# A change to a kernel

A Trainium2 kernel in raw Bass. Each change is traced through the code before it is run; then its result is given, and at the end why.

## The inputs

From the reference program:

~~~python
kernel_name = 'mk_perceiver_d2_seqx_r4_6875f8'
~~~

The reference program's inputs, by name, type and shape:

~~~text
x: float32 [2, 256, 256]
ctx_1024: float32 [2, 4096, 256]
L0_xattn_Wq: float32 [256, 512]
L0_xattn_Wk: float32 [256, 512]
L0_xattn_Wv: float32 [256, 512]
L0_xattn_Wo: float32 [512, 256]
L0_xattn_bo: float32 [256]
L0_attn_wq: float32 [256, 256]
L0_attn_wk: float32 [256, 256]
L0_attn_wv: float32 [256, 256]
L0_attn_wgq: float32 [256, 128]
L0_attn_wgk: float32 [256, 128]
L0_attn_wgv: float32 [256, 128]
L0_attn_r_out_w: float32 [128, 256]
L0_attn_gate_local_w: float32 [16, 16]
L0_attn_gate_remote_w: float32 [16, 16]
L0_attn_w_out: float32 [256, 256]
L0_ffn_gate_w: float32 [256, 8]
L0_ffn_w1: float32 [8, 256, 1024]
L0_ffn_b1: float32 [8, 1024]
L0_ffn_w2: float32 [8, 1024, 256]
L0_ffn_b2: float32 [8, 256]
L1_xattn_wq: float32 [256, 256]
L1_xattn_bq: float32 [256]
L1_xattn_wk: float32 [256, 256]
L1_xattn_bk: float32 [256]
L1_xattn_wv: float32 [256, 256]
L1_xattn_bv: float32 [256]
L1_xattn_wo: float32 [256, 256]
L1_xattn_bo: float32 [256]
L1_attn_w: float32 [256]
L1_attn_u: float32 [256]
L1_attn_mix_k: float32 [256]
L1_attn_mix_v: float32 [256]
L1_attn_mix_r: float32 [256]
L1_attn_Wk: float32 [256, 256]
L1_attn_Wv: float32 [256, 256]
L1_attn_Wr: float32 [256, 256]
L1_attn_Wo: float32 [256, 256]
L1_ffn_Wr: float32 [8, 256]
L1_ffn_W1: float32 [8, 256, 1024]
L1_ffn_W2: float32 [8, 1024, 256]
~~~

## The kernel

This version passes the check below. Parts that the changes do not touch are left out, as marked.

~~~python
import numpy as np
import concourse.bass as bass
from concourse import mybir
from contextlib import ExitStack
F32 = mybir.dt.float32
F32R = mybir.dt.float32r
U32 = mybir.dt.uint32
ALU = mybir.AluOpType
ACT = mybir.ActivationFunctionType
AX = mybir.AxisListType
B, S, D = 2, 256, 256
TOK = B * S
TT = TOK // 128
CTX = 4096
CHUNK = 512
NCH = CTX // CHUNK
KT = CHUNK // 128
EPS = 1e-5
NEG = -1e30
BLOCK_ENGINES = 4
class Cross:
    def __init__(self, layer, heads, dim):
        self.layer, self.heads, self.dim = layer, heads, dim
        self.hid = heads * dim
        self.tiles = self.hid // 128
        self.hpt = heads // self.tiles
        self.groups = self.hid // 64
        self.hpg = heads // self.groups
        self.scale = float(dim) ** -0.5
        self.units = self.groups * (1 if self.hpg == 1 else KT)
        self.upg = self.units // self.groups
X0 = Cross(0, 8, 64)
X1 = Cross(1, 16, 16)
def perceiver(nc, ins, out, upto=6):
    ctx = ExitStack()
    with ctx:
        def sb(name, shape, dt=F32):
            return ctx.enter_context(nc.sbuf_tensor(name, shape, dt))
        def sem(name):
            return ctx.enter_context(nc.semaphore(name))
# ... lines 41 to 48 left out
        q_hi = sb("q_hi", [128, 16, S], F32R)
# ... lines 50 to 53 left out
        c_hi = sb("c_hi", [128, 2, CHUNK], F32R)
        c_lo = sb("c_lo", [128, 2, CHUNK], F32R)
        k_max = [sb(f"k_max{i}", [128, CHUNK], F32R) for i in range(2)]
        w_split = sb("w_split", [128, 4, 1024], F32R)
        wk_hi, wk_lo, wv_hi, wv_lo = (w_split[:, n, :].rearrange("p (f n) -> p f n", f=2) for n in range(4))
# ... lines 59 to 61 left out
        V = sb("V", [128, KT, 512])
        P = sb("P", [128, 4, 1024])
# ... lines 64 to 71 left out
        bank = [ctx.enter_context(nc.psum_tensor(f"bank{i}", [128, 512], F32)) for i in (0, 1)]
        score = [ctx.enter_context(nc.psum_tensor(f"score{i}", [128, 1024], F32)) for i in range(2)]
        bank += [ctx.enter_context(nc.psum_tensor(f"bank{i}", [128, 512], F32)) for i in (6, 7)]
# ... lines 75 to 79 left out
        def phase(name, keys):
            return {k: sem(f"{name}_{k}") for k in keys.split()}
        CA = {c.layer: phase(f"ca{c.layer}", "w w0 whl qp q wo wop op res bias" + (" wT wTc pad" if c.layer else "")) for c in (X0, X1)}
        class Phase:
            def __init__(self, sems, base):
                self.sems, self.base = sems, base
            def __getitem__(self, key):
                return self.sems[key]
            def n(self, key, count):
                return count + self.base[key]
        ACC_AHEAD = 3 * KT
        def max_counts(c, b):
            return dict(qh=c.heads, qhh=2 * c.groups, ql=c.heads, ctx=16 * NCH, tr=2 * NCH, ch=2 * NCH, cl=2 * NCH,
                        kp=c.tiles * NCH, kev=c.tiles * NCH, s=c.heads * NCH, red=c.heads * NCH,
                        m=1, mt=1, mr=1, md=16)
        def att_counts(c, b):
            own = dict(z=1, acc=8 * KT * NCH, osb=0) if c.layer == 0 else dict(z=1 - b, acc=0, osb=2)
            return dict(ctx=16 * NCH, tr=2 * NCH, ch=2 * NCH, cl=2 * NCH, vp=KT * NCH, v=KT * NCH, khi=c.groups * NCH,
                        kl=c.groups * NCH, s=c.units * NCH,
                        p=c.units * NCH, pfree=4 + c.units * NCH, d=1, rd=1, o=4, **own)
# ... lines 100 to 103 left out
        def once(name, looped, rest=""):
            sems = {k: sem(f"{name}_{k}") for k in (*looped, *rest.split())}
            for k, e in looped.items():
                ahead[e].append(sems[k])
            return Phase(sems, {k: int(k in looped) for k in sems})
        def signal_ahead(eng, name):
            for s in ahead[name]:
                eng.sem_inc(s, 1)
        def runs(name, counts):
            sems, base, made = {k: sem(f"{name}_{k}") for k in counts(X0, 0)}, {k: 1 for k in counts(X0, 0)}, {}
            for k in sems:
                ahead[signals[k]].append(sems[k])
            for c in (X0, X1):
                for b in range(B):
                    credit = {"s": c.hpt} if name == "max" else {"s": c.upg, "acc": ACC_AHEAD if c.layer == 0 else 0}
                    made[c.layer, b] = Phase(sems, {k: n + credit.get(k, 0) for k, n in base.items()})
                    for k, total in counts(c, b).items():
                        base[k] += total + credit.get(k, 0)
            return made
        ln_counts = dict(var=1, std=1, xn=TT, tr=1, xT=2)
        ln_sems = {k: sem(f"ln_{k}") for k in ln_counts}
        LN = [Phase(ln_sems, {k: n * total for k, total in ln_counts.items()}) for n in range(6)]
        MAXP, ATT = runs("max", max_counts), runs("att", att_counts)
        block = ctx.enter_context(nc.Block())
        def stage_end(eng, n):
            eng.drain().then_inc(stage_done, 1)
            eng.wait_ge(stage_done, BLOCK_ENGINES * n)
        def hidden_of(c, g):
            return g // 2, 64 * (g % 2)
# ... lines 133 to 141 left out
        Vp = V[:, :, :].rearrange("p a (h d) -> p a h d", h=16)
        def bc(ap, axis, n):
            new = ap.unsqueeze(axis)
            shape = list(new.shape)
            shape[axis] = n
            return new.broadcast_to(shape)
        NHL, NHG, HD, LAT = 16, 8, 16, 64
        GRP = S // LAT
# ... lines 150 to 181 left out
        def upto_t(counts, t):
            return sum(counts[:t])
        E, F = 8, 1024
        FM = F // 128
# ... lines 186 to 223 left out
        SL = 2 * TOK
# ... lines 225 to 227 left out
        PA = arena[:, 6144:10240].rearrange("p (t s) -> p t s", t=TT)
        PW = arena[:, 10240:14336].rearrange("p (t s) -> p t s", t=TT)
        PWT = arena[:, 14336:18432].rearrange("p (e t) -> p e t", e=E)
# ... lines 231 to 235 left out
        before = P[:, 3, 0:128]
        @block.sync
        def _(sp):
            signal_ahead(sp, "sp")
            sp.dma_start(x[:], ins["x"].rearrange("b (u p) d -> p (b u) d", p=128)).then_inc(x_in, 16)
            def cross(c, stage):
# ... lines 242 to 262 left out
                for b in range(B):
                    chunks = ins["ctx_1024"][b].rearrange("(c k p) d -> c p k d", k=KT, p=128)
                    m, t = MAXP[c.layer, b], ATT[c.layer, b]
                    for ph in (m, t):
# ... lines 267 to 275 left out
                        if ph is m:
                            sp.wait_ge(m["mr"], m.n("mr", 1))
                            sp.dma_start(q_lm[64:65, 0:c.heads, :].rearrange("a h q -> a (h q)").bitcast(F32),
                                         shift[0:2 * c.heads, :].bitcast(F32)).then_inc(m["md"], 16)
                    if b == 1 and c.layer == 0:
                        sp.wait_ge(MAXP[0, 1]["ql"], MAXP[0, 1].n("ql", c.heads))
                        sp.dma_start(wout, ins["L0_xattn_Wo"].rearrange("(k p) n -> p k n", p=128)).then_inc(a["wo"], 16)
            def stage_free(n):
                sp.wait_ge(stage_done, BLOCK_ENGINES * n)
            def local_attention():
                stage_free(1)
                for n, w in enumerate(("wq", "wk", "wv")):
                    sp.dma_start(la_wqkv[:, n], ins[f"L0_attn_{w}"].rearrange("(f p) n -> p f n", p=128)).then_inc(la["w"], 16)
                for n, w in enumerate(("wgq", "wgk", "wgv")):
                    sp.dma_start(la_wg[:, n], ins[f"L0_attn_{w}"].rearrange("(f p) n -> p f n", p=128)).then_inc(la["w"], 16)
                sp.dma_start(la_rout, ins["L0_attn_r_out_w"]).then_inc(la["w"], 16)
                sp.dma_start(la_wout, ins["L0_attn_w_out"].rearrange("(f p) n -> p f n", p=128)).then_inc(la["w"], 16)
                for n, w in enumerate(("gate_local_w", "gate_remote_w")):
                    for f in range(2):
                        sp.dma_start(la_gcol[:, f, n:n + 1],
                                     ins[f"L0_attn_{w}"][8 * f:8 * f + 8, :].rearrange("h (d a) -> (h d) a", a=1)).then_inc(la["w"], 16)
            def dense_mixture():
                stage_free(2)
                sp.dma_start(gate_w, ins["L0_ffn_gate_w"].rearrange("(f p) e -> p f e", p=128)).then_inc(gm["w"], 16)
                sp.dma_start(b2sb, ins["L0_ffn_b2"]).then_inc(gm["w"], 16)
                sp.dma_start(b1n, ins["L0_ffn_b1"].rearrange("e (m p) -> (e m) p", p=128)).then_inc(gm["w"], 16)
                w1d = ins["L0_ffn_w1"].rearrange("e (f p) n -> e p f n", p=128)
                w2d = ins["L0_ffn_w2"].rearrange("e (k p) n -> e p k n", p=128)
                with sp.Fori(0, E) as e:
                    sp.wait_ge(em["w1l"], em.n("w1l", e))
                    sp.dma_start(w1raw, w1d[bass.ds(e, 1)].rearrange("a p f n -> p (a f) n")).then_inc(em["w"], 16)
                    sp.wait_ge(em["w2l"], em.n("w2l", e))
                    sp.dma_start(w2raw, w2d[bass.ds(e, 1)].rearrange("a p k n -> p (a k) n")).then_inc(em["w"], 16)
            def rwkv():
                stage_free(4)
                for n, w in enumerate(("Wk", "Wv", "Wr", "Wo")):
                    sp.dma_start(rw_nat[:, n], ins[f"L1_attn_{w}"].rearrange("(o p) n -> p o n", p=128)).then_inc(rw["w"], 16)
                for n, w in enumerate(("w", "u", "mix_k", "mix_v", "mix_r")):
                    for f in range(2):
                        sp.dma_start(rw_vec[:, n, f:f + 1], ins[f"L1_attn_{w}"][128 * f:128 * f + 128].rearrange("(p a) -> p a", a=1)).then_inc(rw["v"], 16)
            def chunk_mixture():
                stage_free(5)
                sp.dma_start(wr_nat, ins["L1_ffn_Wr"]).then_inc(cm["wr"], 16)
                w1d = ins["L1_ffn_W1"].rearrange("e (f p) n -> e p f n", p=128)
                w2d = ins["L1_ffn_W2"].rearrange("e (k p) n -> e p k n", p=128)
                with sp.Fori(0, E) as e:
                    sp.wait_ge(cm["h"], cm.n("h", FM * e))
                    sp.dma_start(cw1, w1d[bass.ds(e, 1)].rearrange("a p f n -> p (a f) n")).then_inc(cm["w"], 16)
                    sp.wait_ge(cm["y"], cm.n("y", e))
                    sp.dma_start(cw2, w2d[bass.ds(e, 1)].rearrange("a p k n -> p (a k) n")).then_inc(cm["w2"], 16)
# ... lines 326 to 335 left out
        def _(pool):
            chain = [0]
            def link(i):
                chain[0] += 1
                i.then_inc(pool_chain, 1)
                pool.wait_ge(pool_chain, chain[0])
# ... lines 342 to 364 left out
            def cross(c, stage):
                for b in range(B):
# ... lines 367 to 373 left out
                    if c.layer == 1 and b == 0:
                        pool.wait_ge(CA[1]["wop"], 1)
                        link(pool.memset(V[:], 0.0))
                        pool.memset(Vp[:, :, :, 16:17], 1.0).then_inc(t["z"], 1)
                    if c.layer == 1:
                        continue
                    with pool.Fori(0, NCH) as i:
                            def sums(u):
                                pool.wait_ge(t["p"], t.n("p", i * 8 + u + 1))
                                for k in range(KT):
                                    n = (i * 8 + u) * KT + k
                                    if k == 0 and u == 0:
                                        pool.wait_ge(t["z"], t.n("z", 1))
                                    pool.wait_ge(t["acc"], t.n("acc", n))
                                    pool.tensor_tensor(acc_p[:, u, :], acc_p[:, u, :],
                                                       P[:, u % 4, k * S:(k + 1) * S], ALU.add).then_inc(t["acc"], 1)
# ... lines 390 to 408 left out
            def chunk_mixture():
                link(pool.iota(iota_s, pattern=[[1, SL]], base=0, channel_multiplier=0, allow_small_or_imprecise_dtypes=True))
                link(pool.memset(before, 1.0))
                pool.affine_select(out=before, in_=before, compare_op=ALU.is_gt, fill=0.0, base=0,
                                   pattern=[[1, 128]], channel_multiplier=-1).then_inc(cm["iota"], 1)
# ... lines 414 to 428 left out
        def _(act):
            chain = [0]
            def link(i):
                chain[0] += 1
                i.then_inc(act_chain, 1)
                act.wait_ge(act_chain, chain[0])
            def layer_norm(n):
                ln = LN[n]
                act.wait_ge(ln["var"], ln.n("var", 1))
                act.activation(rstd[:], mv[:, :, 1], ACT.Sqrt).then_inc(ln["std"], 1)
                act.wait_ge(ln["tr"], ln.n("tr", 1))
                act.activation(xnT[:, 0, :], bank[0][:], ACT.Copy).then_inc(ln["xT"], 1)
            def context_high(c, ph, f, i, dst):
                act.wait_ge(ph["tr"], ph.n("tr", 2 * i + f + 1))
                act.activation(c_hi[:, f, :], dst[:], ACT.Copy).then_inc(ph["ch"], 1)
            def cross(c, stage):
                a = CA[c.layer]
# ... lines 446 to 459 left out
                for b in range(B):
                    m, t = MAXP[c.layer, b], ATT[c.layer, b]
                    for h0 in range(0, c.heads, c.hpg):
# ... lines 463 to 465 left out
                        if b == 1 and g == 0:
                            act.wait_ge(ATT[c.layer, 0]["s"], ATT[c.layer, 0].n("s", NCH * c.units))
                        for half in (0, 64):
                            act.activation(q_hh[half:half + 64, h0:h0 + c.hpg, :],
                                           q_hi[r:r + 64, h0:h0 + c.hpg, :].bitcast(F32), ACT.Copy).then_inc(m["qhh"], 1)
                    if b == 1:
                        act.wait_ge(ATT[c.layer, 0]["vp"], ATT[c.layer, 0].n("vp", KT * NCH))
                    with act.Fori(0, NCH) as i:
                        act.wait_ge(m["kp"], m.n("kp", c.tiles * i))
                        for f in range(2):
                            context_high(c, m, f, i, bank[f])
                        for n in range(c.tiles):
                            act.wait_ge(m["kp"], m.n("kp", c.tiles * i + n + 1))
                            act.wait_ge(m["s"], m.n("s", (c.tiles * i + n - 1) * c.hpt))
                            src = bank[2 + n % 2][:]
                            dst = Kst[c.layer][:, n, bass.ts(i, CHUNK)]
                            if c.layer == 0:
                                act.activation(dst, src, ACT.Copy)
                                act.activation(k_max[n % 2][:], src, ACT.Copy).then_inc(m["kev"], 1)
                            else:
                                act.activation(dst, src, ACT.Identity, bias=bias[:, 2 + n:3 + n])
                                act.activation(k_max[n % 2][:], src, ACT.Identity, bias=bias[:, 2 + n:3 + n]).then_inc(m["kev"], 1)
                    act.wait_ge(m["mt"], m.n("mt", 1))
                    act.activation(shift[0:2 * c.heads, :], bank[0][0:2 * c.heads, 0:128], ACT.Copy).then_inc(m["mr"], 1)
                    with act.Fori(0, NCH) as i:
                        for u in range(c.units):
                            n = i * c.units + u
                            act.wait_ge(t["s"], t.n("s", n + 1))
                            act.wait_ge(t["pfree"], t.n("pfree", n + 1))
                            if c.layer == 0:
                                act.wait_ge(t["acc"], t.n("acc", (n - 3) * KT))
                            act.activation(P[:, u % 4, :], score[u % 2][:], ACT.Exp).then_inc(t["p"], 1)
                            if u < 2:
                                if u == 0:
                                    act.wait_ge(t["vp"], t.n("vp", KT * i))
                                context_high(c, t, u, i, bank[2])
                    if c.layer == 1:
                        act.wait_ge(t["pfree"], t.n("pfree", NCH * c.units + 4))
                        for k in range(2):
                            act.activation(P[:, 0, 512 * k:512 * k + 512], bank[k][:], ACT.Copy).then_inc(t["osb"], 1)
# ... lines 506 to 533 left out
            def rwkv():
                act.wait_ge(rw["v"], 160)
                act.activation(rw_wexp, rw_vec[:, 0, :], ACT.Exp).then_inc(rw["we"], 1)
                act.wait_ge(rw["pj"], 6)
                for m in range(2):
                    act.activation(rw_sr[:, m].rearrange("p b t -> p (b t)"), bank[2 + m][:], ACT.Sigmoid).then_inc(rw["sr"], 1)
                act.wait_ge(rw["a"], 1)
                act.activation(rw_A[:], rw_A[:], ACT.Exp)
                act.activation(rw_Bc[:], rw_Bc[:], ACT.Exp)
                act.activation(rw_A2[:], rw_A2[:], ACT.Exp)
                act.activation(rw_B2[:], rw_B2[:], ACT.Exp).then_inc(rw["a2"], 1)
            def chunk_mixture():
                act.wait_ge(cm["t"], cm.n("t", 1))
                act.activation(tw[:, 1, :], tw[:, 0, :], ACT.Exp).then_inc(cm["ex"], 1)
                with act.Fori(0, E) as e:
                    for m in range(FM):
                        act.wait_ge(cm["h"], cm.n("h", FM * e + m + 1))
                        act.wait_ge(cm["y"], cm.n("y", e))
                        act.activation(hT[:, m, :], bank[m % 2][:, 0:128], ACT.Gelu).then_inc(cm["g"], 1)
# ... lines 553 to 578 left out
        def _(pe):
            mm = nc.tensor.matmul
            def layer_norm(n):
                ln = LN[n]
                pe.wait_ge(ln["xn"], ln.n("xn", TT))
                for f in range(2):
                    for t in range(TT):
                        last = nc.tensor.transpose(bank[f][:, 128 * t:128 * t + 128], xn[:, t, 128 * f:128 * f + 128], ident[:])
                last.then_inc(ln["tr"], 1)
            def turn_chunk(ph, f, i, dst):
                if f == 0:
                    pe.wait_ge(ph["ctx"], ph.n("ctx", 16 * i + 16))
                for k in range(KT):
                    last = nc.tensor.transpose(dst[:, 128 * k:128 * k + 128], c_in[:, k, 128 * f:128 * f + 128], ident[:])
                last.then_inc(ph["tr"], 1)
            def three(dst, pairs):
                for n, (l, r) in enumerate(pairs):
                    last = mm(dst, l, r, start=(n == 0), stop=(n == len(pairs) - 1))
                return last
            def cross(c, stage):
# ... lines 599 to 627 left out
                for b in range(B):
                    m, t = MAXP[c.layer, b], ATT[c.layer, b]
                    pe.sem_inc(m["s"], c.hpt)
                    pe.wait_ge(m["qh"], m.n("qh", c.heads))
                    if b == 0:
                        pe.wait_ge(a["whl"], 2)
                        pe.wait_ge(a["q"], c.tiles)
                        if c.layer == 1:
                            pe.wait_ge(a["wop"], 2)
                    if b == 1:
                        pe.wait_ge(ATT[c.layer, 0]["o"], ATT[c.layer, 0].n("o", 4))
                    with pe.Fori(0, NCH) as i:
                        pe.wait_ge(m["cl"], m.n("cl", 2 * i))
                        turn_chunk(m, 0, i, bank[0])
                        turn_chunk(m, 1, i, bank[1])
                        def project(n):
                            if n == 0:
                                pe.wait_ge(m["cl"], m.n("cl", 2 * i + 2))
                            if n < 2:
                                pe.wait_ge(m["kev"], m.n("kev", c.tiles * i))
                            else:
                                pe.wait_ge(m["kev"], m.n("kev", c.tiles * i + n - 1))
                            cols = slice(128 * n, 128 * n + 128)
                            pairs = [(w[:, f, cols], v[:, f, :]) for f in range(2)
                                     for w, v in ((wk_hi, c_hi), (wk_hi, c_lo), (wk_lo, c_hi))]
                            three(bank[2 + n % 2][:], pairs).then_inc(m["kp"], 1)
                        def maxima(n):
                            pe.wait_ge(m["kev"], m.n("kev", c.tiles * i + n + 1))
                            for j in range(c.hpt):
                                h = n * c.hpt + j
                                if h >= 2:
                                    pe.wait_ge(m["red"], m.n("red", i * c.heads + h - 1))
                                else:
                                    pe.wait_ge(m["red"], m.n("red", i * c.heads))
                                for qt in range(2):
                                    last = mm(score[h % 2][:, 512 * qt:512 * qt + 512], q_hi[:, h, 128 * qt:128 * qt + 128],
                                              k_max[n % 2][:], start=True, stop=True)
                                last.then_inc(m["s"], 1)
                        project(0)
                        for n in range(c.tiles):
                            if n + 1 < c.tiles:
                                project(n + 1)
                            maxima(n)
                    pe.wait_ge(m["m"], m.n("m", 1))
                    nc.tensor.transpose(bank[0][0:2 * c.heads, 0:128], mneg[:, 0:2 * c.heads], ident[:]).then_inc(m["mt"], 1)
                    pe.wait_ge(m["mr"], m.n("mr", 1))
                    pe.sem_inc(t["s"], c.upg)
                    pe.sem_inc(t["pfree"], 4)
                    for k in range(2):
                        for n in range(4):
                            mm(bank[k][:, 128 * n:128 * n + 128], zeros[:], zeros[:], start=(n == 0), stop=False, skip_group_check=True)
                    pe.wait_ge(m["md"], m.n("md", 16))
                    pe.wait_ge(m["ql"], m.n("ql", c.heads))
                    pe.wait_ge(m["qhh"], m.n("qhh", 2 * c.groups))
                    if c.layer == 1 and b == 0:
                        pe.wait_ge(t["z"], t.n("z", 1))
                    with pe.Fori(0, NCH) as i:
                        def turn(f):
                            pe.wait_ge(t["cl"], t.n("cl", 2 * i + f))
                            turn_chunk(t, f, i, bank[2])
                        def values(k):
                            if k == 0:
                                pe.wait_ge(t["cl"], t.n("cl", 2 * i + 2))
                            pe.wait_ge(t["v"], t.n("v", KT * i + k))
                            cols = slice(128 * k, 128 * k + 128)
                            pairs = [(v[:, f, cols], w[:, f, 0:c.hid]) for f in range(2)
                                     for v, w in ((c_hi, wv_hi), (c_hi, wv_lo), (c_lo, wv_hi))]
                            three(bank[3][:, 0:c.hid], pairs).then_inc(t["vp"], 1)
                        def scores(u):
                            g = u // c.upg
                            if u % c.upg == 0:
                                pe.wait_ge(t["kl"], t.n("kl", i * c.groups + g + 1))
                            if u >= 2:
                                pe.wait_ge(t["p"], t.n("p", i * c.units + u - 1))
                            else:
                                pe.wait_ge(t["s"], t.n("s", i * c.units))
                                if u == 0:
                                    pe.wait_ge(t["p"], t.n("p", i * c.units))
                            hl, h1 = k_hl[g % 2], k_h1[g % 2]
                            if c.layer == 0:
                                for k in range(KT):
                                    o = score[u % 2][:, S * k:S * k + S]
                                    cols = slice(128 * k, 128 * k + 128)
                                    mm(o, hl[:, cols], q_hh[:, g, :], start=True, stop=False)
                                    last = mm(o, h1[:, cols], q_lm[0:65, g, :], start=False, stop=True)
                            else:
                                cols = slice(128 * (u % KT), 128 * (u % KT) + 128)
                                for j in range(0, 4, 2):
                                    h = 4 * g + j
                                    o = score[u % 2][:, S * j:S * j + 2 * S]
                                    mm(o, hl[:, cols], q_hh[:, h:h + 2, :], start=True, stop=False)
                                    last = mm(o, h1[:, cols], q_lm[0:65, h:h + 2, :], start=False, stop=True)
                            last.then_inc(t["s"], 1)
                        def weigh(u):
                            if c.layer == 0:
                                pe.wait_ge(t["p"], t.n("p", i * 8 + u + 2))
                                if u == 0:
                                    pe.wait_ge(t["v"], t.n("v", KT * i + KT))
                                for k in range(KT):
                                    for j in range(2):
                                        p = u // 2
                                        last = mm(bank[p // 2][64 * j:64 * j + 64, S * (p % 2):S * (p % 2) + S],
                                                  V[:, k, 64 * (u + j):64 * (u + j) + 64], P[:, (u + j) % 4, S * k:S * k + S],
                                                  start=False, stop=False, skip_group_check=True, tile_position=(0, 64 * j))
                                last.then_inc(t["pfree"], 2)
                            else:
                                g, k = u // KT, u % KT
                                pe.wait_ge(t["p"], t.n("p", i * 16 + u + 1))
                                pe.wait_ge(t["v"], t.n("v", KT * i + k + 1)) if u < 4 else None
                                for j in range(4):
                                    last = mm(bank[g // 2][32 * j:32 * j + 32, S * (g % 2):S * (g % 2) + S],
                                              Vp[:, k, 4 * g + j, :], P[:, u % 4, S * j:S * j + S],
                                              start=False, stop=False, skip_group_check=True, tile_position=(0, 32 * j))
                                last.then_inc(t["pfree"], 1)
                        extra = {0: [lambda: turn(0)], 1: [lambda: turn(1)], 2: [lambda: values(0), lambda: values(1)],
                                 3: [lambda: values(2), lambda: values(3)]}
                        for u in range(c.units):
                            scores(u)
                            for e in extra.get(u, ()):
                                e()
                            if c.layer == 0:
                                if u in (3, 4, 6):
                                    weigh({3: 0, 4: 2, 6: 4}[u])
                            elif u >= 3:
                                weigh(u - 3)
                        if c.layer == 0:
                            weigh(6)
                        else:
                            for u in (13, 14, 15):
                                weigh(u)
                    pe.wait_ge(t["p"], t.n("p", NCH * c.units))
                    if c.layer == 0:
                        pe.wait_ge(t["acc"], t.n("acc", NCH * 8 * KT))
                        for h in range(8):
                            p, j = h // 2, h % 2
                            last = mm(score[0][64 * j:64 * j + 64, S * p:S * p + S], ones[:, 0:64], acc_p[:, h, :],
# ... lines 764 to 774 left out
                for n in range(TT):
                    if n >= 2:
                        pe.wait_ge(a["res"], n - 1)
                    for k in range(4):
                        mm(bank[2 + n % 2][:, 0:D], oT[:, k, 128 * n:128 * n + 128], wout[:, k, :], start=(k == 0), stop=False)
                    mm(bank[2 + n % 2][:, 0:D], ones[0:1, :], row[0:1, 0:D], start=False, stop=True).then_inc(a["op"], 1)
            def local_attention():
                pe.wait_ge(la["w"], 192)
                step = [0]
                def project(pairs, out=None):
                    n = step[0]
                    if n >= 2:
                        pe.wait_ge(la["pe"], n - 1)
                    dst = bank[2 + n % 2][:] if out is None else out
                    width = pairs[0][1].free_size()
                    for k, (l, r) in enumerate(pairs):
                        last = mm(bank[2 + n % 2][:, 0:width], l, r, start=(k == 0), stop=(k == len(pairs) - 1))
                    last.then_inc(la["pj"], 1)
                    step[0] += 1
# ... lines 794 to 814 left out
                for t in range(TT):
# ... lines 816 to 859 left out
                    pe.wait_ge(la["rtc"], t + 1)
                    mm(bank[1][:, 256:512], la_rqT, la_rout, start=True, stop=True).then_inc(la["rem"], 1)
                    pe.wait_ge(la["cb"], t + 1)
                    for f in range(2):
# ... lines 864 to 869 left out
            def logits(g, n, w):
                pe.wait_ge(LN[n]["xT"], LN[n].n("xT", 2))
                for t in range(TT):
                    for f in range(2):
                        last = mm(bank[2][:, E * t:E * t + E], xnT[:, f, 128 * t:128 * t + 128], w[:, f, :], start=(f == 0), stop=(f == 1))
                last.then_inc(g["lp"], 1)
            def dense_mixture():
# ... lines 877 to 888 left out
                with pe.Fori(0, E) as e:
                    pe.wait_ge(em["w1l"], em.n("w1l", e + 1))
                    for m in range(FM):
# ... lines 892 to 896 left out
                        three(bank[m % 2][:], [(w[:, f, cols], r[:, f, :]) for f in range(2)
                                               for w, r in ((w1_hi, c_hi), (w1_hi, c_lo), (w1_lo, c_hi))]).then_inc(em["h"], 1)
                    pe.wait_ge(em["hl"], em.n("hl", FM * e + FM))
                    pe.wait_ge(em["w2l"], em.n("w2l", e + 1))
# ... lines 901 to 1016 left out
        def _(dve):
            v = nc.vector
            chain = [0]
            def link(i):
                chain[0] += 1
                i.then_inc(dve_chain, 1)
                dve.wait_ge(dve_chain, chain[0])
            def layer_norm(n):
# ... lines 1025 to 1030 left out
                link(last)
                v.tensor_scalar(mv[:, :, 1], mv[:, :, 1], EPS, None, ALU.add).then_inc(ln["var"], 1)
                dve.wait_ge(ln["std"], ln.n("std", 1))
                link(v.reciprocal(rstd[:], rstd[:]))
# ... lines 1035 to 1038 left out
                dve.wait_ge(ln["xT"], ln.n("xT", 2))
            def context_low(ph, f, i, src):
                dve.wait_ge(ph["ch"], ph.n("ch", 2 * i + f + 1))
                v.tensor_tensor(c_lo[:, f, :], src[:], c_hi[:, f, :].bitcast(F32), ALU.subtract).then_inc(ph["cl"], 1)
            def cross(c, stage):
                a = CA[c.layer]
# ... lines 1045 to 1062 left out
                for n in range(c.tiles):
                    dve.wait_ge(a["qp"], n + 1)
                    if c.layer == 0:
                        v.tensor_scalar(qT[:, n, :], bank[2 + n % 2][:], c.scale, None, ALU.mult).then_inc(a["q"], 1)
                    else:
                        v.tensor_scalar(qT[:, 2 + n, :], bank[2 + n % 2][:], bias[:, n:n + 1], c.scale, ALU.add, ALU.mult).then_inc(a["q"], 1)
                dve.wait_ge(a["q"], c.tiles)
                if c.layer == 1:
                    dve.wait_ge(a["wop"], 1)
                    v.tensor_copy(wout, score[0][:].rearrange("p (k n) -> p k n", k=4)).then_inc(a["wop"], 1)
                mask = mask_half if c.layer == 0 else mask_16th
                qt0 = 0 if c.layer == 0 else 2
                for b in range(B):
                    m, t = MAXP[c.layer, b], ATT[c.layer, b]
                    toks = slice(b * S, b * S + S)
                    for h in range(c.heads):
                        v.tensor_scalar(q_hi[:, h, :], qT[:, qt0 + h // c.hpt, toks], mask[:, h % c.hpt:h % c.hpt + 1], None,
                                        ALU.mult).then_inc(m["qh"], 1)
                    dve.wait_ge(m["qh"], m.n("qh", c.heads))
                    for h in range(c.heads):
                        _, r = hidden_of(c, h // c.hpg)
                        v.scalar_tensor_tensor(out=q_lm[0:64, h, :], in0=qT[r:r + 64, qt0 + h // c.hpt, toks],
                                               scalar=mask[r:r + 64, h % c.hpt:h % c.hpt + 1], in1=q_hi[r:r + 64, h, :].bitcast(F32),
                                               op0=ALU.mult, op1=ALU.subtract).then_inc(m["ql"], 1)
                    with dve.Fori(0, NCH) as i:
                        for f in range(2):
                            context_low(m, f, i, bank[f])
                        for h in range(c.heads):
                            dve.wait_ge(m["s"], m.n("s", i * c.heads + h + 1))
                            v.tensor_reduce(mx[:, bass.ds(i, 1), 2 * h:2 * h + 2], score[h % 2][:].rearrange("p (q k) -> p q k", q=2),
                                            AX.X, ALU.max).then_inc(m["red"], 1)
                    dve.wait_ge(m["red"], m.n("red", NCH * c.heads))
                    v.tensor_reduce(mneg[:, 0:2 * c.heads], mx[:, :, 0:2 * c.heads].rearrange("p c h -> p h c"), AX.X, ALU.max,
                                    negate=True).then_inc(m["m"], 1)
                    with dve.Fori(0, NCH) as i:
                        def split(g):
                            n = i * c.groups + g
                            tile, r = hidden_of(c, g)
                            src = Kst[c.layer][r:r + 64, tile, bass.ts(i, CHUNK)]
                            dve.wait_ge(t["s"], t.n("s", (n - 1) * c.upg))
                            v.tensor_copy(k_hl[g % 2][r:r + 64, :], src).then_inc(t["khi"], 1)
                            v.tensor_copy(k_h1[g % 2][0:64, :], src)
                            dve.wait_ge(t["khi"], t.n("khi", n + 1))
                            v.tensor_tensor(k_hl[g % 2][64 - r:128 - r, :], src, k_hl[g % 2][r:r + 64, :].bitcast(F32),
                                            ALU.subtract).then_inc(t["kl"], 1)
                        def values(k):
                            dve.wait_ge(t["vp"], t.n("vp", KT * i + k + 1))
                            if k == 0:
                                dve.wait_ge(t["pfree"], t.n("pfree", c.units * i + 4))
                            if c.layer == 0:
                                v.tensor_copy(V[:, k, :], bank[3][:]).then_inc(t["v"], 1)
                            else:
                                v.tensor_copy(Vp[:, k, :, 0:16], bank[3][:, 0:256].rearrange("p (h d) -> p h d", h=16)).then_inc(t["v"], 1)
                        low = lambda f: context_low(t, f, i, bank[2])
                        if c.layer == 0:
# ... lines 1118 to 1124 left out
                    dve.wait_ge(t["d"], t.n("d", 1))
                    dve.wait_ge(t["pfree"], t.n("pfree", NCH * c.units + 4))
                    if c.layer == 0:
                        v.reciprocal(P[:, 1, :], score[0][:]).then_inc(t["rd"], 1)
                        dve.wait_ge(t["rd"], t.n("rd", 1))
                        for k in range(4):
                            v.tensor_tensor(oT[:, k, toks], bank[k // 2][:, S * (k % 2):S * (k % 2) + S], P[:, 1, S * k:S * k + S],
                                            ALU.mult).then_inc(t["o"], 1)
                    else:
                        v.reciprocal(P[:, 1, :], score[0][:]).then_inc(t["rd"], 1)
                        dve.wait_ge(t["rd"], t.n("rd", 1))
                        for k in range(4):
                            link(v.tensor_tensor(oT[:, k, toks], bank[k // 2][:, S * (k % 2):S * (k % 2) + S], P[:, 1, S * k:S * k + S],
                                                 ALU.mult))
                            v.tensor_scalar(oT[:, k, toks], oT[:, k, toks], bias[:, 4 + k:5 + k], None, ALU.add).then_inc(t["o"], 1)
                for n in range(TT):
                    dve.wait_ge(a["op"], n + 1)
                    v.tensor_tensor(x[:, n, :], bank[2 + n % 2][:, 0:D], x[:, n, :], ALU.add).then_inc(a["res"], 1)
            def local_attention():
# ... lines 1144 to 1171 left out
                for t in range(TT):
# ... lines 1173 to 1187 left out
                    dve.wait_ge(la["sb"], bufs)
                    v.tensor_reduce(la_m[:, 0:NHL], la_S[:, :, 0:keys], AX.X, ALU.max, negate=True).then_inc(la["m"], 1)
                    dve.wait_ge(la["o"], 2 * t + 1)
                    link(v.scalar_tensor_tensor(out=la_LS, in0=bank[1][:].rearrange("p (h n) -> p h n", h=NHG), scalar=HD ** -0.5,
                                                in1=bc(la_lmask[:, u, :], 1, NHG), op0=ALU.mult, op1=ALU.add))
                    v.tensor_reduce(la_m[:, NHL:], la_LS, AX.X, ALU.max, negate=True).then_inc(la["m"], 1)
                    for n in range(0, la_quads[t], 2):
                        dve.wait_ge(la["tr"], quads + n + 1)
# ... lines 1196 to 1201 left out
                    O = bank[0][:, 0:408].rearrange("p (h d) -> p h d", d=17)
# ... lines 1203 to 1231 left out
            def dense_mixture():
# ... lines 1233 to 1247 left out
                dve.wait_ge(gm["done"], 1)
                v.tensor_tensor(x[:], score[0][:].rearrange("p (t d) -> p t d", t=TT), x[:], ALU.add).then_inc(gm["done"], 1)
                dve.wait_ge(gm["done"], 2)
                with dve.Fori(0, E) as e:
# ... lines 1252 to 1396 left out
_INS = ['x', 'ctx_1024', 'L0_xattn_Wq', 'L0_xattn_Wk', 'L0_xattn_Wv', 'L0_xattn_Wo', 'L0_xattn_bo', 'L0_attn_wq', 'L0_attn_wk',
# ... lines 1398 to 1402 left out
def kernel(**inputs):
# ... lines 1404 to 1407 left out
    for name in _INS:
        a = np.ascontiguousarray(inputs[name])
        arrays[f"in_{name}"] = a
        aps[name] = nc.dram_tensor(f"in_{name}", a.shape, mybir.dt.from_np(a.dtype), kind="ExternalInput").ap()
    out = nc.dram_tensor("out_x", (B, S, D), F32, kind="ExternalOutput").ap()
# ... lines 1413 to 1416 left out
~~~

## The check

Each version is built for the chip and then run in the instruction-level simulator with its race detector on. The run must end, and the outputs must be finite and agree with the reference within bounds. A version can fail by a data race, a semaphore race, a deadlock, NaN or inf, wrong values, a read of memory that it has not written, or a refusal by the build. The simulator fills memory that was never written with NaN and refuses most reads of bytes that still belong to an earlier tile.

## Change 1, to the kernel above

~~~diff
--- before.py
+++ after.py
@@ -470,11 +470,12 @@
                                            q_hi[r:r + 64, h0:h0 + c.hpg, :].bitcast(F32), ACT.Copy).then_inc(m["qhh"], 1)
                     if b == 1:
                         act.wait_ge(ATT[c.layer, 0]["vp"], ATT[c.layer, 0].n("vp", KT * NCH))
-                    with act.Fori(0, NCH) as i:
+                    def high(i):
                         act.wait_ge(m["kp"], m.n("kp", c.tiles * i))
                         for f in range(2):
                             context_high(c, m, f, i, bank[f])
-                        for n in range(c.tiles):
+                    def keep(i, tiles):
+                        for n in tiles:
                             act.wait_ge(m["kp"], m.n("kp", c.tiles * i + n + 1))
                             act.wait_ge(m["s"], m.n("s", (c.tiles * i + n - 1) * c.hpt))
                             src = bank[2 + n % 2][:]
@@ -485,6 +486,16 @@
                             else:
                                 act.activation(dst, src, ACT.Identity, bias=bias[:, 2 + n:3 + n])
                                 act.activation(k_max[n % 2][:], src, ACT.Identity, bias=bias[:, 2 + n:3 + n]).then_inc(m["kev"], 1)
+                    def chunk(i, last=False):
+                        keep(i, range(1, c.tiles))
+                        if not last:
+                            high(i + 1)
+                            keep(i + 1, range(1))
+                    high(0)
+                    keep(0, range(1))
+                    with act.Fori(0, NCH - 1) as i:
+                        chunk(i)
+                    chunk(NCH - 1, last=True)
                     act.wait_ge(m["mt"], m.n("mt", 1))
                     act.activation(shift[0:2 * c.heads, :], bank[0][0:2 * c.heads, 0:128], ACT.Copy).then_inc(m["mr"], 1)
                     with act.Fori(0, NCH) as i:
@@ -636,38 +647,49 @@
                             pe.wait_ge(a["wop"], 2)
                     if b == 1:
                         pe.wait_ge(ATT[c.layer, 0]["o"], ATT[c.layer, 0].n("o", 4))
-                    with pe.Fori(0, NCH) as i:
+                    def turn_both(i):
                         pe.wait_ge(m["cl"], m.n("cl", 2 * i))
                         turn_chunk(m, 0, i, bank[0])
                         turn_chunk(m, 1, i, bank[1])
-                        def project(n):
-                            if n == 0:
-                                pe.wait_ge(m["cl"], m.n("cl", 2 * i + 2))
-                            if n < 2:
-                                pe.wait_ge(m["kev"], m.n("kev", c.tiles * i))
+                    def project(i, n):
+                        if n == 0:
+                            pe.wait_ge(m["cl"], m.n("cl", 2 * i + 2))
+                        if n < 2:
+                            pe.wait_ge(m["kev"], m.n("kev", c.tiles * i))
+                        else:
+                            pe.wait_ge(m["kev"], m.n("kev", c.tiles * i + n - 1))
+                        cols = slice(128 * n, 128 * n + 128)
+                        pairs = [(w[:, f, cols], v[:, f, :]) for f in range(2)
+                                 for w, v in ((wk_hi, c_hi), (wk_hi, c_lo), (wk_lo, c_hi))]
+                        three(bank[2 + n % 2][:], pairs).then_inc(m["kp"], 1)
+                    def maxima(i, n, heads):
+                        pe.wait_ge(m["kev"], m.n("kev", c.tiles * i + n + 1))
+                        for j in heads:
+                            h = n * c.hpt + j
+                            if h >= 2:
+                                pe.wait_ge(m["red"], m.n("red", i * c.heads + h - 1))
                             else:
-                                pe.wait_ge(m["kev"], m.n("kev", c.tiles * i + n - 1))
-                            cols = slice(128 * n, 128 * n + 128)
-                            pairs = [(w[:, f, cols], v[:, f, :]) for f in range(2)
-                                     for w, v in ((wk_hi, c_hi), (wk_hi, c_lo), (wk_lo, c_hi))]
-                            three(bank[2 + n % 2][:], pairs).then_inc(m["kp"], 1)
-                        def maxima(n):
-                            pe.wait_ge(m["kev"], m.n("kev", c.tiles * i + n + 1))
-                            for j in range(c.hpt):
-                                h = n * c.hpt + j
-                                if h >= 2:
-                                    pe.wait_ge(m["red"], m.n("red", i * c.heads + h - 1))
-                                else:
-                                    pe.wait_ge(m["red"], m.n("red", i * c.heads))
-                                for qt in range(2):
-                                    last = mm(score[h % 2][:, 512 * qt:512 * qt + 512], q_hi[:, h, 128 * qt:128 * qt + 128],
-                                              k_max[n % 2][:], start=True, stop=True)
-                                last.then_inc(m["s"], 1)
-                        project(0)
-                        for n in range(c.tiles):
-                            if n + 1 < c.tiles:
-                                project(n + 1)
-                            maxima(n)
+                                pe.wait_ge(m["red"], m.n("red", i * c.heads))
+                            for qt in range(2):
+                                last = mm(score[h % 2][:, 512 * qt:512 * qt + 512], q_hi[:, h, 128 * qt:128 * qt + 128],
+                                          k_max[n % 2][:], start=True, stop=True)
+                            last.then_inc(m["s"], 1)
+                    def chunk(i, last=False):
+                        for n in range(1, c.tiles):
+                            project(i, n)
+                            maxima(i, n - 1, range(c.hpt))
+                        if last:
+                            maxima(i, c.tiles - 1, range(c.hpt))
+                        else:
+                            turn_both(i + 1)
+                            maxima(i, c.tiles - 1, range(c.hpt - 1) if c.layer == 0 else range(c.hpt - 2))
+                            project(i + 1, 0)
+                            maxima(i, c.tiles - 1, range(c.hpt - 1, c.hpt) if c.layer == 0 else range(c.hpt - 2, c.hpt))
+                    turn_both(0)
+                    project(0, 0)
+                    with pe.Fori(0, NCH - 1) as i:
+                        chunk(i)
+                    chunk(NCH - 1, last=True)
                     pe.wait_ge(m["m"], m.n("m", 1))
                     nc.tensor.transpose(bank[0][0:2 * c.heads, 0:128], mneg[:, 0:2 * c.heads], ident[:]).then_inc(m["mt"], 1)
                     pe.wait_ge(m["mr"], m.n("mr", 1))
@@ -681,7 +703,28 @@
                     pe.wait_ge(m["qhh"], m.n("qhh", 2 * c.groups))
                     if c.layer == 1 and b == 0:
                         pe.wait_ge(t["z"], t.n("z", 1))
-                    with pe.Fori(0, NCH) as i:
+                    def weigh(i, u):
+                        if c.layer == 0:
+                            pe.wait_ge(t["p"], t.n("p", i * 8 + u + 2))
+                            if u == 0:
+                                pe.wait_ge(t["v"], t.n("v", KT * i + KT))
+                            for k in range(KT):
+                                for j in range(2):
+                                    p = u // 2
+                                    last = mm(bank[p // 2][64 * j:64 * j + 64, S * (p % 2):S * (p % 2) + S],
+                                              V[:, k, 64 * (u + j):64 * (u + j) + 64], P[:, (u + j) % 4, S * k:S * k + S],
+                                              start=False, stop=False, skip_group_check=True, tile_position=(0, 64 * j))
+                            last.then_inc(t["pfree"], 2)
+                        else:
+                            g, k = u // KT, u % KT
+                            pe.wait_ge(t["p"], t.n("p", i * 16 + u + 1))
+                            pe.wait_ge(t["v"], t.n("v", KT * i + k + 1)) if u < 4 else None
+                            for j in range(4):
+                                last = mm(bank[g // 2][32 * j:32 * j + 32, S * (g % 2):S * (g % 2) + S],
+                                          Vp[:, k, 4 * g + j, :], P[:, u % 4, S * j:S * j + S],
+                                          start=False, stop=False, skip_group_check=True, tile_position=(0, 32 * j))
+                            last.then_inc(t["pfree"], 1)
+                    def chunk(i, first=False):
                         def turn(f):
                             pe.wait_ge(t["cl"], t.n("cl", 2 * i + f))
                             turn_chunk(t, f, i, bank[2])
@@ -718,27 +761,6 @@
                                     mm(o, hl[:, cols], q_hh[:, h:h + 2, :], start=True, stop=False)
                                     last = mm(o, h1[:, cols], q_lm[0:65, h:h + 2, :], start=False, stop=True)
                             last.then_inc(t["s"], 1)
-                        def weigh(u):
-                            if c.layer == 0:
-                                pe.wait_ge(t["p"], t.n("p", i * 8 + u + 2))
-                                if u == 0:
-                                    pe.wait_ge(t["v"], t.n("v", KT * i + KT))
-                                for k in range(KT):
-                                    for j in range(2):
-                                        p = u // 2
-                                        last = mm(bank[p // 2][64 * j:64 * j + 64, S * (p % 2):S * (p % 2) + S],
-                                                  V[:, k, 64 * (u + j):64 * (u + j) + 64], P[:, (u + j) % 4, S * k:S * k + S],
-                                                  start=False, stop=False, skip_group_check=True, tile_position=(0, 64 * j))
-                                last.then_inc(t["pfree"], 2)
-                            else:
-                                g, k = u // KT, u % KT
-                                pe.wait_ge(t["p"], t.n("p", i * 16 + u + 1))
-                                pe.wait_ge(t["v"], t.n("v", KT * i + k + 1)) if u < 4 else None
-                                for j in range(4):
-                                    last = mm(bank[g // 2][32 * j:32 * j + 32, S * (g % 2):S * (g % 2) + S],
-                                              Vp[:, k, 4 * g + j, :], P[:, u % 4, S * j:S * j + S],
-                                              start=False, stop=False, skip_group_check=True, tile_position=(0, 32 * j))
-                                last.then_inc(t["pfree"], 1)
                         extra = {0: [lambda: turn(0)], 1: [lambda: turn(1)], 2: [lambda: values(0), lambda: values(1)],
                                  3: [lambda: values(2), lambda: values(3)]}
                         for u in range(c.units):
@@ -746,15 +768,19 @@
                             for e in extra.get(u, ()):
                                 e()
                             if c.layer == 0:
-                                if u in (3, 4, 6):
-                                    weigh({3: 0, 4: 2, 6: 4}[u])
+                                if u == 1 and not first:
+                                    weigh(i - 1, 6)
+                                if u in (3, 5, 7):
+                                    weigh(i, u - 3)
                             elif u >= 3:
-                                weigh(u - 3)
-                        if c.layer == 0:
-                            weigh(6)
-                        else:
-                            for u in (13, 14, 15):
-                                weigh(u)
+                                weigh(i, u - 3)
+                            elif not first:
+                                weigh(i - 1, 13 + u)
+                    chunk(0, first=True)
+                    with pe.Fori(1, NCH) as i:
+                        chunk(i)
+                    for u in ((6,) if c.layer == 0 else (13, 14, 15)):
+                        weigh(NCH - 1, u)
                     pe.wait_ge(t["p"], t.n("p", NCH * c.units))
                     if c.layer == 0:
                         pe.wait_ge(t["acc"], t.n("acc", NCH * 8 * KT))
@@ -1084,13 +1110,21 @@
                         v.scalar_tensor_tensor(out=q_lm[0:64, h, :], in0=qT[r:r + 64, qt0 + h // c.hpt, toks],
                                                scalar=mask[r:r + 64, h % c.hpt:h % c.hpt + 1], in1=q_hi[r:r + 64, h, :].bitcast(F32),
                                                op0=ALU.mult, op1=ALU.subtract).then_inc(m["ql"], 1)
-                    with dve.Fori(0, NCH) as i:
-                        for f in range(2):
-                            context_low(m, f, i, bank[f])
-                        for h in range(c.heads):
+                    def reduce(i, heads):
+                        for h in heads:
                             dve.wait_ge(m["s"], m.n("s", i * c.heads + h + 1))
                             v.tensor_reduce(mx[:, bass.ds(i, 1), 2 * h:2 * h + 2], score[h % 2][:].rearrange("p (q k) -> p q k", q=2),
                                             AX.X, ALU.max).then_inc(m["red"], 1)
+                    def low_both(i):
+                        for f in range(2):
+                            context_low(m, f, i, bank[f])
+                    low_both(0)
+                    ahead_of = c.heads - 3
+                    with dve.Fori(0, NCH - 1) as i:
+                        reduce(i, range(ahead_of))
+                        low_both(i + 1)
+                        reduce(i, range(ahead_of, c.heads))
+                    reduce(NCH - 1, range(c.heads))
                     dve.wait_ge(m["red"], m.n("red", NCH * c.heads))
                     v.tensor_reduce(mneg[:, 0:2 * c.heads], mx[:, :, 0:2 * c.heads].rearrange("p c h -> p h c"), AX.X, ALU.max,
                                     negate=True).then_inc(m["m"], 1)
~~~

### Trace

1. Hunks in diff order.
- ACT max loop: becomes `high(i)`, `keep(i, tiles)` and a rotated `chunk`; touches c_hi, Kst, k_max, banks 0 to 3, and semaphores kp, tr, ch, s, kev.
- PE max loop: becomes `turn_both`, `project(i, n)`, `maxima(i, n, heads)` and a rotated `chunk`; touches banks 0 to 3, score, and cl, kev, red, kp, s.
- PE attention, first part: `weigh(i, u)` is hoisted with its chunk index as a parameter, and the loop body becomes `chunk(i, first)`.
- PE attention, second part: the old nested `weigh` is removed.
- PE attention, third part: the last weighs of a chunk move into the next chunk; touches V, P, banks 0 and 1, pfree, p, v.
- DVE max loop: `reduce` and `low_both` are rotated with `ahead_of = c.heads - 3`; touches score, mx, c_lo, red, cl.

2. Constants. Layer 0: heads 8, tiles 4, hpt 2, groups 8, units 8, upg 1. Layer 1: heads 16, tiles 2, hpt 8, groups 4, units 16, upg 4. KT is 4 and NCH is 8.

3. ACT max loop, layer 0. The order is high(0), keep tile 0, then per chunk keep tiles 1 to 3, high(i+1), keep(i+1, tile 0). Can high(1) overwrite c_hi under a running projection? It waits kp for `c.tiles * i` with i=1, so 4 projections are complete. Can keep(1, tile 0) overwrite k_max[0] too soon? It waits s for (4+0-1)*2 = 6 heads; tile 2, the last user of k_max[0], covers heads 4 and 5. The s count closes it. In layer 1 the same wait is (2-1)*8 = 8 heads, all of tile 0, which is the user of k_max[0].

4. PE max loop, data. `turn_both(i+1)` waits cl for 2(i+1), so both context_low reads of banks 0 and 1 for chunk i are over; each of those waited on ch, so ACT's reads are over too. `project(i+1, 0)` writes bank[2] after kev reaches tiles*(i+1), so every evacuation of chunk i is done. c_lo is rewritten only after ch(i+1), and ACT raises that only after all projections of chunk i. No overlap is visible. The SP reload of c_in (lines 267 to 275) is left out.

5. Max loop, progress in layer 0. PE turns chunk i+1 after heads 4 and 5, then issues head 6, which needs red 8i+5, meaning heads 0 to 4. DVE reduces range(5), exactly those, and then runs `low_both(i+1)`. That needs ch, hence tr (already issued by PE) and keep tile 3, which needs s of 8i+4. Then `project(i+1, 0)` gets its cl, and head 7 needs red 8i+6, which DVE supplies as the first reduce after the lows. Every wait has a predecessor that can run.

6. Max loop, progress in layer 1. PE issues heads 8 to 13, then the projection, then 14 and 15. Head 13 needs red 16i+12 and DVE reduces range(13) before the lows. Head 14 needs 16i+13, already supplied. The last trip, i=7, has no turn on PE, no high on ACT and no low on DVE; ACT, PE and DVE totals are 8 chunks each. The max phase holds.

7. Attention in layer 0. Chunk i runs scores 0 with turn 0, scores 1 with turn 1 and then `weigh(i - 1, 6)`, then scores 2 with values 0 and 1. Exponent of unit 8i+2 needs pfree 8i+3, that is 8i-1 weighed units beside the four initial ones; weigh(i-1, 6) brings 8i, and it is issued before scores(2). Weigh 2 after scores(5): scores(5) needs p 8i+4, and exp 3 needs only 8i weighed. Weigh 4 after scores(7): scores(7) needs p 8i+6, and exp 5 needs 8i+2 weighed, which weigh(i, 0) gives.

8. V in layer 0. DVE's `values(0)` waits `t.n("pfree", c.units * i + 4)`, 8i weighed units, so the late weigh 6 finishes before V is overwritten. Because weigh 6 stands at u=1 and values stand at u=2, PE reaches the weigh before any wait on V of the new chunk. That order is what layer 1 must also keep.

9. Attention in layer 1, chunk 0. Weighs 0 to 12 run after scores 3 to 15. At the end of chunk 0, 13 units are weighed. `pfree` above its base stands at 4 + 13 = 17. DVE has raised v four times.

10. Chunk 1, u=0: scores(0), turn(0), then `weigh(i - 1, 13 + u)`, unit 13; pfree 18. u=1: scores(1), turn(1), weigh of unit 14; pfree 19. u=2: scores(2), then `for e in extra.get(u, ()): e()` with `2: [lambda: values(0), lambda: values(1)]`; the weigh of unit 15 stands only after that loop, in `elif not first`.

11. Question: can PE's values(1) in chunk 1 finish before unit 15 is weighed? PE values(0) waits v for 4*1+0 = 4, satisfied, and raises vp. PE values(1) executes `pe.wait_ge(t["v"], t.n("v", KT * i + k))`, v of 5. The fifth v comes from DVE `values(0)` of chunk 1, which first executes, for k == 0, `dve.wait_ge(t["pfree"], t.n("pfree", c.units * i + 4))`: 16 + 4 = 20. Only 19 are there. The twentieth is `last.then_inc(t["pfree"], 1)` of weigh(0, 15), later in PE's own stream than the blocked wait.

12. Could another increment fill the gap? `att_counts` gives pfree=4 + units*NCH, which is the initial `pe.sem_inc(t["pfree"], 4)` plus one per weighed unit; the `runs` base accounts for the single signal_ahead, and the credit dictionary names only s and acc. Could DVE raise v first by another k? The layer 1 call order is in left-out lines 1118 to 1124, but values(1) on DVE waits vp of 4+2 = 6, and PE has issued five projections. So no DVE values call of chunk 1 can complete, whatever the order. The old code ran weighs 13 to 15 before the next chunk, so pfree was 20 by then.

13. Remaining place: the closing weigh of chunk 7 after the loop, and `dve.wait_ge(t["pfree"], ... NCH * c.units + 4)`, total 132 in layer 1; consistent, but not reached.

14. Weighing: the max rotation and the layer 0 attention hold on the printed lines. Layer 1, b=0, attention chunk 1 has a closed cycle: PE waits for v, DVE waits for pfree, and the pfree increment stands behind PE's wait. It is met on every schedule. The forecast is a deadlock.

Verdict before the run: it deadlocks (chance of passing: 3 in 100).

### Result

The version deadlocked.

~~~text
DeadlockException: Deadlock detected!
simulate(): machine quiescent with 18 timeline(s) still parked — deadlock:
  Core 0: PE waits for DVE, DVE waits for PE.
  The program has branches, so an instruction said to be still to come may never run.
  Core 0: PE is stuck at I-4575 (Matmult, kernel.py:607): att_v (Sem155) is 69 and must be >= 70. DVE I-7329 (TensorCopy, kernel.py:1149) adds 1 on each pass of its loop, and DVE is stuck in that loop at I-7329; 7 more instructions would add to it.
  Core 0: DVE is stuck at I-7329 (TensorCopy, kernel.py:1149): att_pfree (Sem160) is 156 and must be >= 157. PE I-4533 (Matmult, kernel.py:723) adds 1 on each pass of its loop, and PE is stuck in that loop
~~~

## Trying a fix

Step 11 found this: with layer 1 bases 65 and 137, `att_v` 69/70 is its v of 5, `att_pfree` 156/157 its pfree of 20. The message's end is cut. The late weighs, unit 15 included, must precede the `extra` calls; layer 0's weigh 6 already precedes its values.

~~~diff
--- before.py
+++ after.py
@@ -766,4 +766,6 @@
                         for u in range(c.units):
                             scores(u)
+                            if c.layer == 1 and u < 3 and not first:
+                                weigh(i - 1, 13 + u)
                             for e in extra.get(u, ()):
                                 e()
@@ -775,6 +777,4 @@
                             elif u >= 3:
                                 weigh(i, u - 3)
-                            elif not first:
-                                weigh(i - 1, 13 + u)
                     chunk(0, first=True)
                     with pe.Fori(1, NCH) as i:
~~~

Unit 15 now raises pfree to 20 before `values(0)` and `values(1)`, so DVE can write V and raise v. The moved weighs wait only on p up to 16i, which `scores(0)` already required, and exponents 16i+1 to 16i+3 still get their slots. Counts and accumulation order stay the same. The remaining risk is a fault in layer 1's later chunks or b=1, or one in the left-out DVE call order. Chance of passing: 90 in 100.

The patched version passed the check.

The pass confirms that PE and DVE get past the blocked waits and that layer 1's later chunks and b=1 hold in the simulator; the patched version was not run on a chip. It cures the fault and keeps the rotation. "The late weighs ... must precede the `extra` calls" is too wide: units 13 and 14 could stay behind `turn(0)` and `turn(1)`. Unit 15 could also stand between `values(0)` and `values(1)`.

## Why change 1 failed

The deciding rule comes from the code: an increment behind a wait in one engine's stream cannot satisfy what that wait depends on. The old kernel weighed 13, 14 and 15 at the end of each chunk, ahead of the next chunk's values. On a chip. it would hang too (not run); the Trainium skill's page on debugging hangs names unsatisfiable semaphore waits as a cause.

The trace in hindsight. Steps 10 and 11 decided it, by placing unit 15 behind `values(1)` and following the wait through DVE. Step 4 left the reload of c_in open because its lines are not printed. Step 12 met the unprinted layer 1 call order of DVE and closed it by count: `values(1)` would need a sixth vp where five projections exist. The message confirms that DVE stopped on pfree. That the max loops and layer 0 run through, as steps 3 to 8 held, is supported in the simulator by the failing run reaching layer 1 and by the pass of the patched version.

To carry over. When the tail of one loop trip is moved into the next, count the semaphore that the moved work raises at each wait it now stands behind, including waits met through another engine. Do this for each layer's unit count: the tail was safe at u = 1 in layer 0 and one unit late at u = 2 in layer 1.
